# A change to a kernel

A Trainium2 kernel in Tile for eight cores. Each change is traced through the code before it is run; then its result is given, and at the end why.

## The inputs

From the reference program:

~~~python
kernel_name = 'mk_adj_preln_d4_adj_r2_f5057c'
~~~

The reference program's inputs, by name, type and shape, before any split over the cores:

~~~text
x: bfloat16 [4096, 128]
adj: bfloat16 [4096, 4096]
L0_gnn_W: bfloat16 [128, 256]
L0_gnn_b: bfloat16 [128]
L1_gnn_W: bfloat16 [128, 128]
L1_gnn_b: bfloat16 [128]
L2_gnn_W_msg: bfloat16 [128, 128]
L2_gnn_b_msg: bfloat16 [128]
L2_gnn_W_ih: bfloat16 [384, 128]
L2_gnn_W_hh: bfloat16 [384, 128]
L2_gnn_b_ih: bfloat16 [384]
L2_gnn_b_hh: bfloat16 [384]
L3_gnn_W1: bfloat16 [128, 128]
L3_gnn_b1: bfloat16 [128]
L3_gnn_W2: bfloat16 [128, 128]
L3_gnn_b2: bfloat16 [128]
~~~

## The kernel

This version passes the check below. Parts that the changes do not touch are left out, as marked.

~~~python
from contextlib import ExitStack, nullcontext
import concourse.bass as bass
from concourse import mybir
from concourse.masks import make_identity
F32 = mybir.dt.float32
BF16 = mybir.dt.bfloat16
FP16 = mybir.dt.float16
U16 = mybir.dt.uint16
U32 = mybir.dt.uint32
ALU = mybir.AluOpType
ACT = mybir.ActivationFunctionType
AX = mybir.AxisListType
GROUPS = [list(range(8))]
KEY_SHIFT = 2.0**-10
SQ_SCALE = 64.0
def input_shard_spec():
    rows = (("core_a", "core_b", "hbm"), None)
    return {"x": rows, "adj": rows}
def kernel(tc, ins, outs):
    nc = tc.nc
    out = outs[0]
    P = 128
    V, S, G, T = nc.vector, nc.scalar, nc.gpsimd, nc.tensor
    order = ExitStack()
    E = mybir.EngineType
    def manual(*engines):
        order.close()
        order.enter_context(tc.manual_schedule(engines=set(engines)))
    SYNC = mybir.DependencyInfo(mybir.DependencyClass.Sync, mybir.DependencyReason.DATA)
    with ExitStack() as es:
        es.enter_context(order)
        manual(E.PE)
        keep = es.enter_context(tc.sbuf_pool(name="keep", bufs=1))
        work = es.enter_context(tc.sbuf_pool(name="work", bufs=2))
        tiny = es.enter_context(tc.sbuf_pool(name="tiny", bufs=6))
        dram = es.enter_context(tc.tile_pool(name="dram", bufs=1, space=bass.MemoryType.DRAM))
        nat_es = ExitStack()
        nat = nat_es.enter_context(tc.sbuf_pool(name="nat", bufs=1, reuse_waits="tile"))
        x_bf = keep.tile([P, 4, P], BF16, name="x_bf")
        nc.sync.dma_start(out=x_bf[:], in_=ins["x"].rearrange("(p c) d -> p c d", c=4))
        adj_nat = [nat.tile([P, 4, 512], BF16, name=f"adj_nat{r}") for r in range(8)]
        adj_v = ins["adj"].rearrange("(p c) j -> p c j", c=4)
        def load(name, shape, src, eng=nc.sync):
            t = keep.tile(shape, BF16, name=name)
            eng.dma_start(out=t[:], in_=src)
            return t
        row = lambda n: ins[n].rearrange("(o d) -> o d", o=1)
        col = lambda n: ins[n].rearrange("(d o) -> d o", o=1)
        def load_adj(r, cs=slice(0, 4)):
            return nc.sync.dma_start(out=adj_nat[r][:, cs, :], in_=adj_v[:, cs, r * 512 : (r + 1) * 512])
# ... lines 51 to 54 left out
        ones = keep.tile([P, P], BF16, name="ones")
        V.memset(ones[:], 1.0)
        eps5 = keep.tile([P, 1], F32, name="eps5")
        V.memset(eps5[:], 1e-5)
        eps10 = keep.tile([P, 1], F32, name="eps10")
        V.memset(eps10[:], 1e-10)
        scr = keep.tile([P, 2], F32, name="scr")
        S.activation(out=scr[:, :1], in_=eps5[:], func=ACT.Abs_reciprocal_sqrt)
        mhp = keep.tile([P, 4], F32, name="mhp")
        V.memset(mhp[:], -0.5)
        ident = keep.tile([P, P], BF16, name="ident")
        make_identity(nc, ident[:])
        c32 = keep.tile([P, P], FP16, name="c32")
        V.memset(c32[:], 0.0)
        V.memset(c32[:32, :], SQ_SCALE / 32)
        V.memset(c32[32:33, :], SQ_SCALE)
        c32e = keep.tile([96, P], FP16, name="c32e")
# ... lines 72 to 74 left out
        mhalf = keep.tile([P, 33], F32, name="mhalf")
        V.memset(mhalf[:], -0.5 / SQ_SCALE)
        brow = keep.tile([2, 512], BF16, name="brow")
        V.memset(brow[:], 0.0)
        adjT = [keep.tile([P, 4, 512], BF16, name=f"adjT{r}") for r in range(8)]
        def rsqrt_act(dst, v, bias=0.0):
            S.activation(out=dst, in_=v, func=ACT.Abs_reciprocal_sqrt, bias=bias)
        def layer_norm(x, dst, extra=None, pool=False):
            n = len(x)
            st = tiny.tile([P, 4, 6], F32, name="st")
            mv = tiny.tile([P, 4, 2], F32, name="mv")
# ... lines 86 to 88 left out
            rs = tiny.tile([P, 4], F32, name="rs")
            if pool:
                ve = tiny.tile([P, 4], F32, name="ve")
# ... lines 92 to 95 left out
            xm = work.tile([P, 4, P], F32, name="xm", tag="xm")
# ... lines 97 to 105 left out
        def ln_stats(x):
            n = len(x)
            st = tiny.tile([P, 4, 6], F32, name="st")
            mv = tiny.tile([P, 4, 2], F32, name="mv")
# ... lines 110 to 113 left out
            rs = tiny.tile([P, 4], F32, name="rs")
            rsqrt_act(rs[:, :n], mv[:, :n, 1], eps5[:])
            xm = work.tile([P, 4, P], F32, name="xm", tag="xm")
# ... lines 117 to 119 left out
        def ln_out(stats, dst, extra=None):
            rs, xm = stats
            for c in range(len(dst)):
                if extra is None:
                    last = V.tensor_scalar(out=dst[c], in0=xm[:, c, :], scalar1=rs[:, c : c + 1], scalar2=None, op0=ALU.mult)
                else:
                    last = V.tensor_scalar(out=dst[c], in0=xm[:, c, :], scalar1=rs[:, c : c + 1], scalar2=extra[:, c : c + 1], op0=ALU.mult, op1=ALU.mult)
            return last
        h0 = keep.tile([P, 4, P], BF16, name="h0")
        h0_last, _ = layer_norm([x_bf[:, c, :] for c in range(4)], [h0[:, c, :] for c in range(4)])
        h_all0 = nat.tile([P, 8, 4, P], BF16, name="h_all0")
# ... lines 131 to 133 left out
        def after_h0(d):
            tc.add_manual_dep(d.ins, h0_last.ins.name, SYNC, reason="h0 first")
# ... lines 136 to 153 left out
        keys = [keep.tile([P, 4, 1024], F32, name=f"key{i}") for i in range(2)]
# ... lines 155 to 158 left out
        X_all = keep.tile([P, 4, 8, P], FP16, name="X_all")
        G.memset(X_all[:], 0.0)
        shifts = keep.tile([P, 7], U32, name="shifts")
        G.iota(shifts[:], [[1, 7]], base=5, channel_multiplier=0, allow_small_or_imprecise_dtypes=True)
        prow = keep.tile([P, 4], U32, name="prow")
        G.iota(prow[:], [[0, 4]], base=0, channel_multiplier=32, allow_small_or_imprecise_dtypes=True)
        bitm = keep.tile([P, 7], U32, name="bitm")
        G.memset(bitm[:], 1)
        m05 = keep.tile([P, 1], F32, name="m05")
        G.memset(m05[:], -0.5)
        m6 = keep.tile([P, 1], F32, name="m6")
        V.memset(m6[:], -6.0)
        codes0 = keep.tile([P, 4, 28], BF16, name="codes0")
        V.memset(codes0[:], 0.0)
        def bit_codes(dst, src):
            b = tiny.tile([P, 4, 7], U32, name="bits", bufs=2)
            V.tensor_tensor(out=b[:], in0=src.unsqueeze(2).to_broadcast([P, 4, 7]), in1=shifts[:].unsqueeze(1).to_broadcast([P, 4, 7]), op=ALU.logical_shift_right)
            V.tensor_scalar(out=b[:], in0=b[:], scalar1=1, scalar2=None, op0=ALU.bitwise_and)
            V.tensor_scalar(out=dst, in0=b[:], scalar1=2.0, scalar2=-1.0, op0=ALU.mult, op1=ALU.add)
        code32 = keep.tile([P, 32], F32, name="code32")
        G.iota(code32[:], [[1, 32]], base=0, channel_multiplier=0, allow_small_or_imprecise_dtypes=True)
        def agg_mm(ps, h, src, r, t, start, stop):
            T.matmul(ps[:], lhsT=src, rhs=adjT[r][:, t, h * 256 : (h + 1) * 256], start=start, stop=stop)
        def evac_T(ps, name):
            sb = work.tile([P, 256], BF16, name=name)
            S.copy(out=sb[:], in_=ps[:, :256])
            return sb
        waits = {}
        def send_half(cc, h, hall, src):
            with tc.issue_after(waits[id(cc)].ins) if h else nullcontext():
                incs = []
                for c in (2 * h, 2 * h + 1):
                    incs.append(cc.remote_dma_broadcast_einops(hall[:, c], src[:, c, :], remote_sem=cc.sems[c], repeat="R p d -> S p R d"))
                for c in (2 * h, 2 * h + 1):
                    waits[id(cc)] = cc.wait_inc(cc.sems[c], incs[c % 2], acquire=[hall[:, c]])
        def gathered(name, pool=keep):
            return pool.tile([P, 4, 8, P], BF16, name=name)
        x1 = keep.tile([P, 4, P], F32, name="x1")
        g1 = keep.tile([P, 4, P], BF16, name="g1")
        hA1 = gathered("hA1")
        rsum = keep.tile([P, 4], F32, name="rsum")
        dinv = keep.tile([P, 4], F32, name="dinv")
        dd = keep.tile([P, 4], F32, name="dd")
        sqrs = keep.tile([P, 4], F32, name="sqrs")
        top2 = keep.tile([P, 4, 32], F32, name="top2")
        wgT = keep.tile([P, 768], BF16, name="wgT")
        one1 = keep.tile([P, 1], F32, name="one1")
        V.memset(one1[:], 1.0)
        with tc.psum_pool(name="psF", bufs=1, reuse_waits="tile") as psF:
            aggs = [psF.tile([P, 256], F32, name=f"agg{h}") for h in range(2)]
            rp = psF.tile([P, 4], F32, name="rp")
            h0T = keep.tile([P, 512], BF16, name="h0T")
            w0T = keep.tile([P, 256], BF16, name="w0T")
            def transF(dst, srcs):
                pt = psF.tile([P, 512], BF16, name="ptw", tag="o", bufs=2)
                for i, s in enumerate(srcs):
                    T.transpose(pt[:, i * P : (i + 1) * P], s, ident[:])
                V.tensor_copy(out=dst, in_=pt[:, : len(srcs) * P])
            def TR(r):
                for tt in range(2):
                    pt = psF.tile([P, 2, 512], BF16, name="ptb", tag="ptb", bufs=3)
                    for t in range(2):
                        for c in range(4):
                            T.transpose(pt[:, t, c * P : (c + 1) * P], adj_nat[r][:, c, 2 * tt + t : 2 * tt + t + 4 * 127 + 1 : 4], ident[:])
                    (V.tensor_copy if tt == 0 else S.copy)(out=adjT[r][:, 2 * tt : 2 * tt + 2, :], in_=pt[:])
            def TR_half(r, h):
                for tt in range(2):
                    pt = psF.tile([P, 2, 256], BF16, name="pth", tag="ptb", bufs=3)
                    for t in range(2):
                        for i in range(2):
                            tq = 2 * tt + t
                            T.transpose(pt[:, t, i * P : (i + 1) * P], adj_nat[r][:, 2 * h + i, tq : tq + 4 * 127 + 1 : 4], ident[:])
                    (V.tensor_copy if tt == 0 else S.copy)(out=adjT[r][:, 2 * tt : 2 * tt + 2, h * 256 : (h + 1) * 256], in_=pt[:])
            def AG(r, hs=(0, 1)):
                for h in hs:
                    for t in range(4):
                        agg_mm(aggs[h], h, h_all0[:, r, t, :], r, t, r == 0 and t == 0, r == 7 and t == 3)
            def RS(r):
                for t in range(4):
                    for c in range(4):
                        T.matmul(rp[:, c : c + 1], lhsT=adjT[r][:, t, c * P : (c + 1) * P], rhs=ones[:, :1],
                                 start=(r == 0 and t == 0 and c == 0), stop=(r == 7 and t == 3), skip_group_check=True)
            os_ = []
            def o_pre(h):
                o = psF.tile([P, 2, P], F32, name="o", tag="o", bufs=2)
                T.matmul(o[:], lhsT=ones[:1, :], rhs=b0r[:].unsqueeze(1).to_broadcast([1, 2, P]), start=True, stop=True)
                for i in range(2):
                    c = 2 * h + i
                    T.matmul(o[:, i, :], lhsT=h0T[:, c * P : (c + 1) * P], rhs=w0T[:, :P], start=False, stop=False, skip_group_check=True)
                os_.append(o)
            aTs = [None, None]
            def o_fin(h):
                for i in range(2):
                    T.matmul(os_[h][:, i, :], lhsT=aTs[h][:, i * P : (i + 1) * P], rhs=w0T[:, P:], start=False, stop=True, skip_group_check=True)
            for i in range(24):
                pt = psF.tile([P, 512], F32, name="ptx", tag="ptb", bufs=3) if i % 8 == 0 else pt
# ... lines 255 to 275 left out
            def upd0(h):
                hs = slice(2 * h, 2 * h + 2)
                V.scalar_tensor_tensor(out=x1[:, hs, :], in0=os_[h][:], scalar=0.0, in1=x_bf[:, hs, :], op0=ALU.max, op1=ALU.add)
            with tc.collective(replica_groups=GROUPS, shared_outs=[hA1[:, c] for c in range(4)], sems=4) as cc:
# ... lines 280 to 286 left out
                ptg = psF.tile([P, 1024], BF16, name="ptg", tag="ptb", bufs=3)
                for i, t in enumerate([wih[:, g, :] for g in range(3)] + [whh[:, g, :] for g in range(3)]):
                    T.transpose(ptg[:, i * P : (i + 1) * P], t, ident[:])
                S.copy(out=wgT[:], in_=ptg[:, :768])
                ln = ln_stats([x1[:, 2 + i, :] for i in range(2)])
# ... lines 292 to 295 left out
        with tc.psum_pool(name="psum", bufs=2, reuse_waits="tile") as psum:
            def trans(dst, srcs, eng=V):
                pt = psum.tile([P, 1024], BF16, name="pt", tag="o")
                for i, s in enumerate(srcs):
                    T.transpose(pt[:, i * P : (i + 1) * P], s, ident[:])
                (V.tensor_copy if eng is V else S.copy)(out=dst, in_=pt[:, : len(srcs) * P])
            def aggregate(h_all, extra=None, hooks={}, post_jA=None, post_jAB=None):
                ps = [psum.tile([P, 256], F32, name=f"agg{h}", tag="agg") for h in range(2)]
# ... lines 304 to 320 left out
            def keep_warm(n, tag="o"):
                ws = psum.tile([P, 512], F32, name="ws", tag=tag)
                for i in range(n):
                    T.matmul(ws[:], lhsT=ident[:], rhs=adjT[i % 8][:, 0, :], start=True, stop=True)
            w1mT = keep.tile([P, 256], BF16, name="w1mT")
            def bcast_row(name, rw):
                pb = psum.tile([P, P], F32, name="pb", tag="o")
                T.matmul(pb[:], lhsT=ones[:1, :], rhs=rw, start=True, stop=True)
                t = keep.tile([P, P], F32, name=name)
                S.copy(out=t[:], in_=pb[:])
                return t
# ... lines 332 to 335 left out
            bmc = keep.tile([P, 1], F32, name="bmc")
            b31c = keep.tile([P, 1], F32, name="b31c")
            ctab = keep.tile([28, 4, P], BF16, name="ctab")
            def side_work():
                with tc.issue_after(l0_last.ins):
                    cnat = tiny.tile([P, 4, 7], BF16, name="cnat", bufs=1)
                    bit_codes(cnat[:], prow[:])
                    V.tensor_tensor(out=bitm[:], in0=bitm[:], in1=shifts[:], op=ALU.logical_shift_left)
                    for k in range(4):
                        V.tensor_copy(out=codes0[:, k, 7 * k : 7 * k + 7], in_=cnat[:, k, :])
                    V.tensor_copy(out=bmc[:], in_=bmc_bf[:])
                    V.tensor_copy(out=b31c[:], in_=b31c_bf[:])
            def side_work2():
                ptc = psum.tile([28, 4, P], BF16, name="ptc", tag="o")
                for k in range(4):
                    T.transpose(ptc[:, k, :], codes0[:, k, :], ident[:])
                S.copy(out=ctab[:], in_=ptc[:])
            def own_rows(ps, h):
                for i in range(2):
                    T.matmul(ps[:, i * P : (i + 1) * P], lhsT=g1[:, 2 * h + i, :], rhs=ident[:], start=False, stop=True, skip_group_check=True)
            aTl = {}
            o1 = {}
            def evacA(ps):
                aTl[0] = evac_T(ps[0], "aT")
            def dense1(h):
                o = psum.tile([P, 2, P], F32, name="o")
                for i in range(2):
                    T.matmul(o[:, i, :], lhsT=aTl[h][:, i * P : (i + 1) * P], rhs=w1mT[:, :P], start=True, stop=True)
                o1[h] = o
            agg1 = aggregate(hA1, own_rows, hooks={0: evacA, 4: lambda ps: dense1(0)}, post_jA=side_work)
            h2T = keep.tile([P, 512], BF16, name="h2T")
            def h2_trans(h):
                trans(h2T[:, h * 256 : (h + 1) * 256], [h2[:, 2 * h + i, :] for i in range(2)])
            x2 = keep.tile([P, 4, P], F32, name="x2")
            h2 = keep.tile([P, 4, P], BF16, name="h2")
            hA2 = gathered("hA2")
            hhs, sss = {}, {}
            def norm1_a(h):
                hh = work.tile([P, 2, P], F32, name="hh")
                for i in range(2):
                    c = 2 * h + i
                    V.scalar_tensor_tensor(out=hh[:, i, :], in0=o1[h][:, i, :], scalar=dinv[:, c : c + 1], in1=b1b[:], op0=ALU.mult, op1=ALU.add)
                hhs[h] = hh
            def norm1_b(h):
                sqs = work.tile([P, P], F32, name="sqs")
                ss = tiny.tile([P, 2], F32, name="ss")
                for i in range(2):
                    S.activation(out=sqs[:], in_=hhs[h][:, i, :], func=ACT.Square, accum_out=ss[:, i : i + 1])
                ssc = tiny.tile([P, 2], F32, name="ssc")
                V.tensor_scalar_max(out=ssc[:], in0=ss[:], scalar1=1e-24)
                rn = tiny.tile([P, 2], F32, name="rn")
                rsqrt_act(rn[:], ssc[:])
                for i in range(2):
                    c = 2 * h + i
                    V.scalar_tensor_tensor(out=x2[:, c, :], in0=hhs[h][:, i, :], scalar=rn[:, i : i + 1], in1=x1[:, c, :], op0=ALU.mult, op1=ALU.add)
# ... lines 391 to 408 left out
            def gate_pre(h):
                grz = psum.tile([P, 2, 2, P], F32, name="grz", tag="grz")
                gn = psum.tile([P, 2, 2, P], F32, name="gn", tag="gn")
# ... lines 412 to 415 left out
                for i in range(2):
                    c = 2 * h + i
                    lhsT = h2T[:, c * P : (c + 1) * P]
                    T.matmul(grz[:, :, i, :], lhsT=lhsT, rhs=wgT[:, 384:640], start=False, stop=False, skip_group_check=True)
                    T.matmul(gn[:, 1, i, :], lhsT=lhsT, rhs=wgT[:, 640:768], start=False, stop=False, skip_group_check=True)
                gates.append((grz, gn))
            dbc = keep.tile([P, 512], F32, name="dbc")
            def dbc_mm():
                for h in range(2):
                    dbp = psum.tile([P, 256], F32, name="dbp", tag="o")
                    for i in range(2):
                        dg, dgl = dgs[2 * h + i]
                        T.matmul(dbp[:, i * P : (i + 1) * P], lhsT=ones[:], rhs=dg[:], start=True, stop=False)
                        T.matmul(dbp[:, i * P : (i + 1) * P], lhsT=ones[:], rhs=dgl[:], start=False, stop=True)
                    S.copy(out=dbc[:, h * 256 : (h + 1) * 256], in_=dbp[:])
            msg = {}
            def msg_mm(h):
                mT = psum.tile([P, 256], F32, name="mT", tag="o")
                T.matmul(mT[:], lhsT=w1mT[:, P:], rhs=aTl[h][:], start=True, stop=True)
                msgT = work.tile([P, 256], BF16, name="msgT")
                S.activation(out=msgT[:], in_=mT[:], func=ACT.Relu, bias=bmc[:])
                msg[h] = msgT
            def gate_mm(h):
                grz, gn = gates[h]
                for i in range(2):
                    T.matmul(grz[:, :, i, :], lhsT=msg[h][:, i * P : (i + 1) * P], rhs=wgT[:, 0:256], start=False, stop=True, skip_group_check=True)
                for i in range(2):
                    T.matmul(gn[:, 0, i, :], lhsT=msg[h][:, i * P : (i + 1) * P], rhs=wgT[:, 256:384], start=False, stop=True, skip_group_check=True)
            gate_pre(0)
            rg, zg, zn, nn, u1 = {}, {}, {}, {}, {}
            def gru_gates(h):
                grz = gates[h][0]
                rg[h] = work.tile([P, 2, P], F32, name="rg")
                S.activation(out=rg[h][:], in_=grz[:, 0], func=ACT.Sigmoid)
                zg[h] = work.tile([P, 2, P], F32, name="zg")
                S.activation(out=zg[h][:], in_=grz[:, 1], func=ACT.Sigmoid)
                zn[h] = work.tile([P, 2, P], F32, name="zn")
                S.activation(out=zn[h][:], in_=grz[:, 1], func=ACT.Sigmoid, scale=-1.0)
                nn[h] = work.tile([P, 2, P], F32, name="nn")
                u1[h] = work.tile([P, 2, P], F32, name="u1")
            def gru_t(h):
                V.tensor_tensor(out=rg[h][:], in0=rg[h][:], in1=gates[h][1][:, 1], op=ALU.mult)
            def gru_t2(h):
                V.tensor_tensor(out=rg[h][:], in0=rg[h][:], in1=gates[h][1][:, 0], op=ALU.add)
            def gru_n(h):
                return S.activation(out=nn[h][:], in_=rg[h][:], func=ACT.Tanh)
            def gru_u(h, eng):
                hs = slice(2 * h, 2 * h + 2)
                eng.tensor_tensor(out=u1[h][:], in0=zg[h][:], in1=h2[:, hs, :], op=ALU.mult)
                eng.tensor_tensor(out=u1[h][:], in0=u1[h][:], in1=x2[:, hs, :], op=ALU.add)
            def gru_x(h):
                hs = slice(2 * h, 2 * h + 2)
                V.tensor_mul(out=nn[h][:], in0=nn[h][:], in1=zn[h][:])
                V.tensor_add(out=x3[:, hs, :], in0=nn[h][:], in1=u1[h][:])
            stats = {}
            def ln3_stats(h):
                st = tiny.tile([P, 4, 6], F32, name="st")
                mv = tiny.tile([P, 4, 2], F32, name="mv")
# ... lines 474 to 477 left out
                rs = tiny.tile([P, 4], F32, name="rs")
                ve = tiny.tile([P, 4], F32, name="ve")
                V.tensor_scalar_add(out=ve[:, :2], in0=mv[:, :2, 1], scalar1=1e-5)
                G.tensor_tensor(out=rs[:, :2], in0=ve[:, :2], in1=mhp[:, :2], op=ALU.pow)
                xm = work.tile([P, 4, P], F32, name="xm", tag="xm")
# ... lines 483 to 485 left out
            def ln3_out(h):
                rs, xm = stats[h]
                for i in range(2):
                    c = 2 * h + i
                    last = V.tensor_scalar(out=g3[:, c, :], in0=xm[:, i, :], scalar1=rs[:, i : i + 1], scalar2=dd[:, c : c + 1], op0=ALU.mult, op1=ALU.mult)
                return last
            x3 = keep.tile([P, 4, P], F32, name="x3")
            g3 = keep.tile([P, 4, P], BF16, name="g3")
            hA3 = gathered("hA3")
            def gates_A(ps):
                gate_mm(0)
                gru_gates(0)
                gate_pre(1)
            def between():
                h2_trans(1)
                side_work2()
# ... lines 502 to 504 left out
            for c in range(4):
                dgf = work.tile([P, P], F32, name="dgf")
                V.tensor_scalar_mul(out=dgf[:], in0=ident[:], scalar1=dd[:, c : c + 1])
                dg = keep.tile([P, P], BF16, name=f"dg{c}")
                V.tensor_copy(out=dg[:], in_=dgf[:])
                dgl = keep.tile([P, P], BF16, name=f"dgl{c}")
                V.tensor_sub(out=dgl[:], in0=dgf[:], in1=dg[:])
                dgs.append((dg, dgl))
            with tc.collective(replica_groups=GROUPS, shared_outs=[hA3[:, c] for c in range(4)], sems=4) as cc:
# ... lines 514 to 517 left out
                aTl[1] = work.tile([P, 256], BF16, name="aT")
# ... lines 519 to 539 left out
            tab = dram.tile([4096, P], BF16, name="tab")
            tab_v = tab[:].rearrange("(p c r) d -> p c r d", p=P, c=4)
            for h, dep in ((0, g3_last), (1, w3)):
                d = nc.sync.dma_start(out=tab_v[:, 2 * h : 2 * h + 2], in_=hA3[:, 2 * h : 2 * h + 2])
                tc.add_manual_dep(d.ins, dep.ins.name, SYNC, reason="behind the second half's exchange")
            zT = keep.tile([P, 2, 256], BF16, name="zT")
            X = keep.tile([33, 2, 256], FP16, name="X")
            nsq = keep.tile([P, 4], F32, name="nsq")
            z_all = gathered("z_all")
            zsqs, zf, xrs, sps = {}, {}, {}, {}
            def z_evac(ps, h):
                aT = work.tile([P, 256], BF16, name="aT")
                V.tensor_tensor(out=aT[:], in0=ps[h][:], in1=dbc[:, h * 256 : (h + 1) * 256], op=ALU.mult)
                aTl[h] = aT
            def z_mm(h):
                zp = psum.tile([P, 256], F32, name="zp", tag="o")
                T.matmul(zp[:], lhsT=w31[:], rhs=aTl[h][:], start=True, stop=True)
                zf[h] = work.tile([P, 256], F32, name="zf")
                S.activation(out=zf[h][:], in_=zp[:], func=ACT.Identity, bias=b31c[:])
            def z_out(h):
                V.scalar_tensor_tensor(out=zT[:, h, :], in0=zf[h][:], scalar=0.1, in1=zf[h][:], op0=ALU.mult, op1=ALU.max)
                zsq = work.tile([P, 256], F32, name="zsq")
                S.activation(out=zsq[:], in_=zT[:, h, :], func=ACT.Square)
                zsqs[h] = zsq
            def own_z(c):
                return zT[:].rearrange("p h d -> p (h d)")[:, c * P : (c + 1) * P]
            def half_z(pd, c, j, k, first=True):
                T.matmul(pd, lhsT=own_z(c), rhs=z_all[:, j, 4 * k : 4 * k + 4, :], start=first, stop=not first)
            def half_x(pd, j, k):
                T.matmul(pd, lhsT=c32e[:], rhs=X_all[:96, j, 4 * k : 4 * k + 4, :], start=False, stop=True)
            def half_x2(pd, j, k, first):
                rows = slice(64 * k, 64 * k + 64)
                T.matmul(pd, lhsT=c32[rows, :], rhs=X_all[rows, j, 4 * k : 4 * k + 4, :], start=first, stop=not first)
            def dup_x(j):
                nc.sync.dma_start(out=X_all[64:97, j, 4:8, :], in_=X_all[0:33, j, 4:8, :])
            def key_hi(c, j):
                return keys[c % 2][:, j, :].bitcast(FP16).rearrange("p (n two) -> p n two", two=2)[:, :, 1]
            def key_out(dst, pd, c):
                S.activation(out=dst, in_=pd, func=ACT.Identity, scale=2.0, bias=nsq[:, c : c + 1])
            def key_max(c, j):
                V.max(out=top2[:, c, 8 * j : 8 * j + 8], in_=keys[c % 2][:, j, :])
            def sq_mm(h):
                sp = psum.tile([33, 256], F32, name="sp", tag="o")
                T.matmul(sp[:], lhsT=mhalf[:], rhs=zsqs[h][:], start=True, stop=True)
                sps[h] = sp
            def sq_a(h):
                V.tensor_copy(out=X[:, h, :], in_=sps[h][:])
            def sq_b(h):
                V.tensor_sub(out=X[32:33, h, :], in0=sps[h][32:33, :], in1=X[32:33, h, :])
            sqcs = {}
            def own_sq_mm(h):
                sqcs[h] = psum.tile([P, 2], F32, name="sqc", tag="o")
                for i in range(2):
                    T.matmul(sqcs[h][:, i : i + 1], lhsT=zsqs[h][:, i * P : (i + 1) * P], rhs=mhalf[:, :1], start=True, stop=True)
            def own_sq(h):
                V.tensor_scalar(out=nsq[:, 2 * h : 2 * h + 2], in0=sqcs[h][:], scalar1=2.0 * SQ_SCALE, scalar2=-KEY_SHIFT, op0=ALU.mult, op1=ALU.add)
            with tc.collective(replica_groups=GROUPS, shared_outs=[z_all[:, c] for c in range(4)] + [X_all[:33, c] for c in range(4)], sems=8) as cc:
                def tx(dst, src, h, k):
                    zi = src[:].rearrange("p h (c d) -> p (h c) d", c=2)
                    return [cc.remote_dma_broadcast_einops(dst[: src.shape[0], c], zi[:, c], remote_sem=cc.sems[k + c], repeat="R p d -> S p R d") for c in (2 * h, 2 * h + 1)]
                def wt(dst, h, k, incs):
                    for c in (2 * h, 2 * h + 1):
                        w = cc.wait_inc(cc.sems[k + c], incs[c % 2], acquire=[dst[:33, c] if dst is X_all else dst[:, c]])
                    return w
                def zA(ps):
                    z_mm(0)
# ... lines 606 to 617 left out
                early = [[psum.tile([P, 512], F32, name="pd0", tag=t) for t in ("grz", "gn")] for u in range(2)]
                def early_z(u):
                    for k in range(2):
                        half_z(early[u][k][:], 0, u, k)
                def early_x(u):
                    for k in range(2):
                        half_x(early[u][k][:], u, k)
                        key_out(key_hi(0, u)[:, k * 512 : (k + 1) * 512], early[u][k][:], 0)
# ... lines 626 to 632 left out
                sq_a(1)
                sq_b(1)
                with tc.issue_after(w.ins):
                    i3 = tx(X_all, X, 1, 4)
                    w = wt(z_all, 1, 0, i1)
                    w = wt(X_all, 1, 4, i3)
                early_z(1)
                early_x(1)
                dup_x(0); dup_x(1)
                key_max(0, 0)
                own_sq_mm(1)
                own_sq(1)
                key_max(0, 1)
            x3b = keep.tile([P, 4, P], F32, name="x3b")
            for c in range(4):
                d = G.tensor_tensor(out=x3b[:, c, :], in0=x3[:, c, :], in1=side["b2b"][:], op=ALU.add)
                tc.add_manual_dep(d.ins, g3_last.ins.name, SYNC, reason="behind layer 3's features")
        nat_es.close()
        late = es.enter_context(tc.sbuf_pool(name="late", bufs=1, reuse_waits="tile"))
        top = keep.tile([P, 4, 8], F32, name="top")
        idx = keep.tile([P, 4, 4], U32, name="idx")
        qi = keep.tile([P, 4, 4], U32, name="qi")
        mask = late.tile([P, 16, 32], F32, name="mask")
        ohT = late.tile([P, 16, P], BF16, name="ohT")
        gk = [[late.tile([P, P], BF16, name=f"gk{c}_{k}") for k in range(4)] for c in range(4)]
        sw = keep.tile([P, 16], F32, name="sw")
        de = keep.tile([P, 4], F32, name="de")
        ratio = keep.tile([P, 4], F32, name="ratio")
        rat_all = keep.tile([P, 4, 8], F32, name="rat_all")
        ratA = keep.tile([P, 8, 2], F32, name="ratA")
        g4 = keep.tile([P, 4, P], BF16, name="g4")
        rinv = keep.tile([P, 4], F32, name="rinv")
        G.tensor_tensor(out=rinv[:], in0=dd[:], in1=dd[:], op=ALU.mult)
        hA4 = gathered("hA4", late)
        sdiag = late.tile([P, 16, P], BF16, name="sdiag")
        y = late.tile([P, 4, P], BF16, name="y")
        y_all = [late.tile([P, 8, 2, P], BF16, name=f"y_all{h}") for h in range(2)]
        ratio_bf = keep.tile([P, 4, 8], BF16, name="ratio_bf")
        manual(E.PE, E.DVE, E.Activation, E.Pool)
        with tc.psum_pool(name="psD", bufs=3, reuse_waits="tile") as psD:
            agg4b = [psD.tile([P, 512], F32, name=f"agg4{h}", tag=f"agg4{h}", bufs=1) for h in range(2)]
            agg4 = [t[:, :256] for t in agg4b]
            def unit(c, j):
                pd = psD.tile([P, 2, 512], F32, name="pd")
                if c == 0:
                    for k in range(2):
                        half_z(pd[:, k, :], c, j, k)
                    for k in range(2):
                        half_x(pd[:, k, :], j, k)
                else:
                    z_first = j % 2 == 0
                    if z_first:
                        for k in range(2):
                            half_z(pd[:, k, :], c, j, k)
                    for k in range(2):
                        half_x2(pd[:, k, :], j, k, not z_first)
                    if not z_first:
                        for k in range(2):
                            half_z(pd[:, k, :], c, j, k, False)
                key_out(key_hi(c, j), pd[:].rearrange("p a b -> p (a b)"), c)
            def top_(c):
                V.max(out=top[:, c, :], in_=top2[:, c, :])
            def idx_(c, eng=G):
                eng.tensor_copy(out=idx[:, c, :], in_=top[:, c, :].bitcast(U16).rearrange("p (k two) -> p k two", two=2)[:, :4, 0])
            def keep_warm4(n):
                spare = psD.tile([P, 512], F32, name="spare", tag="pd")
                for i in range(n):
                    T.matmul(spare[:], lhsT=ident[:], rhs=adjT[i % 8][:, 0, :], start=True, stop=True)
            def gather(c, k):
                G.indirect_dma_start(
                    out=gk[c][k][:], out_offset=None, in_=tab[:],
                    in_offset=bass.IndirectOffsetOnAxis(ap=idx[:, c, k : k + 1], axis=0),
                )
            code = {}
            bt = late.tile([P, 4, 4, 7], U32, name="bt")
            def bits(c):
                V.tensor_tensor(out=bt[:, c], in0=idx[:, c, :].unsqueeze(2).to_broadcast([P, 4, 7]), in1=bitm[:].unsqueeze(1).to_broadcast([P, 4, 7]), op=ALU.bitwise_and)
            def code_(c):
                code[c] = late.tile([P, 4, 7], BF16, name=f"code{c}")
                S.activation(out=code[c][:], in_=bt[:, c], func=ACT.Sign, bias=m05[:])
            def code_v1(c):
                code[c] = late.tile([P, 4, 7], BF16, name=f"code{c}")
                V.tensor_scalar(out=code[c][:], in0=bt[:, c], scalar1=0, scalar2=None, op0=ALU.is_gt)
            def code_v2(c):
                V.tensor_scalar(out=code[c][:], in0=code[c][:], scalar1=2.0, scalar2=-1.0, op0=ALU.mult, op1=ALU.add)
            def mask_q():
                V.tensor_scalar(out=qi[:], in0=idx[:], scalar1=31, scalar2=None, op0=ALU.bitwise_and)
            def mask_h(h):
                V.tensor_tensor(
                    out=mask[:, 8 * h : 8 * h + 8, :],
                    in0=code32[:].unsqueeze(1).to_broadcast([P, 8, 32]),
                    in1=qi[:, 2 * h : 2 * h + 2, :].rearrange("p c k -> p (c k)").unsqueeze(2).to_broadcast([P, 8, 32]),
                    op=ALU.is_equal,
                )
            codeT = {}
            poT = {}
            def onehot_T1a(c):
                poT[c] = psD.tile([28, P], BF16, name="po", tag="pd")
                T.transpose(poT[c][:], code[c][:].rearrange("p k b -> p (k b)"), ident[:])
            def onehot_T1b(c, eng=S):
                codeT[c] = late.tile([28, P], BF16, name=f"codeT{c}")
                if eng is S:
                    S.copy(out=codeT[c][:], in_=poT[c][:])
                else:
                    V.tensor_copy(out=codeT[c][:], in_=poT[c][:])
            po2 = {}
            def onehot_T2a(c):
                po2[c] = psD.tile([P, 4, P], F32, name="po", tag="pd")
                for k in range(4):
                    T.matmul(po2[c][:, k, :], lhsT=ctab[:, k, :], rhs=codeT[c][:], start=True, stop=True)
            def onehot_T2b(c, eng=S):
                if eng is S:
                    S.activation(out=ohT[:, c * 4 : (c + 1) * 4, :], in_=po2[c][:], func=ACT.Relu, bias=m6[:])
                else:
                    V.tensor_scalar(out=ohT[:, c * 4 : (c + 1) * 4, :], in0=po2[c][:], scalar1=-6.0, scalar2=0.0, op0=ALU.add, op1=ALU.max)
            d2 = tiny.tile([P, 16], F32, name="d2", bufs=1)
            rs2 = tiny.tile([P, 4], F32, name="rs2", bufs=1)
            def d2v(c0, n):
                return d2[:, 4 * c0 : 4 * (c0 + n)]
            def d2_a(c0, n, eng=G):
                topv = top[:, c0 : c0 + n, :].bitcast(FP16).rearrange("p c (k two) -> p c k two", two=2)[:, :, :4, 1]
                eng.tensor_scalar(out=d2v(c0, n).rearrange("p (c k) -> p c k", c=n), in0=topv, scalar1=KEY_SHIFT, scalar2=0.0, op0=ALU.add, op1=ALU.min)
            def d2_b(c0, n, eng=G):
                eng.tensor_scalar(out=d2v(c0, n), in0=d2v(c0, n), scalar1=-65504.0, scalar2=None, op0=ALU.max)
            def weights(c0, n):
                cs = slice(c0, c0 + n)
                dv = d2[:, 4 * c0 : 4 * (c0 + n)]
                S.activation(out=dv, in_=dv, func=ACT.Ln, scale=-1.0, bias=eps10[:])
                S.activation(out=dv, in_=dv, func=ACT.Exp, scale=0.5)
                for c in range(c0, c0 + n):
                    S.activation(out=sw[:, 4 * c : 4 * c + 4], in_=d2[:, 4 * c : 4 * c + 4], func=ACT.Exp, scale=-0.5, accum_out=rs2[:, c : c + 1])
                for c in range(c0, c0 + n):
                    S.activation(out=rs2[:, c : c + 1], in_=rs2[:, c : c + 1], func=ACT.Ln, scale=rinv[:, c : c + 1], bias=one1[:])
                S.activation(out=ratio[:, cs], in_=rs2[:, cs], func=ACT.Exp, scale=-0.5)
            def weights_a(c):
                dv = d2[:, 4 * c : 4 * c + 4]
                S.activation(out=dv, in_=dv, func=ACT.Ln, scale=-1.0, bias=eps10[:])
            def weights_b(c):
                dv = d2[:, 4 * c : 4 * c + 4]
                S.activation(out=dv, in_=dv, func=ACT.Exp, scale=0.5)
                S.activation(out=sw[:, 4 * c : 4 * c + 4], in_=dv, func=ACT.Exp, scale=-0.5, accum_out=rs2[:, c : c + 1])
            def weights_c(c):
                S.activation(out=rs2[:, c : c + 1], in_=rs2[:, c : c + 1], func=ACT.Ln, scale=rinv[:, c : c + 1], bias=one1[:])
                S.activation(out=ratio[:, c : c + 1], in_=rs2[:, c : c + 1], func=ACT.Exp, scale=-0.5)
            def scale_own(c, eng=V):
                if eng is S:
                    S.mul(out=g4[:, c, :], in_=g3[:, c, :], mul=ratio[:, c : c + 1])
                else:
                    eng.tensor_scalar_mul(out=g4[:, c, :], in0=g3[:, c, :], scalar1=ratio[:, c : c + 1])
            def agg4_mm(h, src, r, t, start, stop):
                T.matmul(agg4[h], lhsT=src, rhs=adjT[r][:, t, h * 256 : (h + 1) * 256], start=start, stop=stop)
            def lap2(h, c, lo=0, hi=8):
                for r in range(lo, hi):
                    agg4_mm(h, hA4[:, c, r, :], r, c, c == 0 and r == 0, c == 3 and r == 7)
            with tc.collective(replica_groups=GROUPS, shared_outs=[ratA[:], rat_all[:, 2], rat_all[:, 3]] + [hA4[:, c] for c in range(4)], sems=7) as cc:
                def tx_g4(c):
                    return cc.remote_dma_broadcast_einops(hA4[:, c], g4[:, c, :], remote_sem=cc.sems[c], repeat="R p d -> S p R d")
                def tx_r(dst, src, k, pat):
                    return cc.remote_dma_broadcast_einops(dst, src, remote_sem=cc.sems[k], repeat=pat)
                units = [(c, j) for c in range(4) for j in range(4)]
                for n, (c, j) in enumerate(units):
                    if n >= 2:
                        unit(c, j)
                        key_max(c, j)
                    if (c, j) in ((0, 2), (0, 3)):
                        dup_x(j)
                    if n == 3:
                        top_(0); idx_(0); d2_a(0, 1); d2_b(0, 1)
                        for k in range(4):
                            gather(0, k)
                    elif n == 4:
                        bits(0)
                    elif n == 6:
                        weights_a(0)
                    elif n == 7:
                        weights_b(0)
                        top_(1)
                    elif n == 8:
                        weights_c(0)
                        scale_own(0, S)
                        gi = [tx_g4(0)]
                        idx_(1); d2_a(1, 1); d2_b(1, 1)
                        for k in range(2):
                            gather(1, k)
                    elif n == 9:
                        bits(1)
                        code_(0)
                    elif n == 11:
                        weights(1, 1)
                        scale_own(1, S)
                        rA = tx_r(ratA[:], ratio[:, 0:2], 4, "R p c -> S p R c")
                        gi.append(tx_g4(1))
                        gather(1, 2)
                        code_(1)
                        top_(2); idx_(2); d2_a(2, 1); d2_b(2, 1)
                        gather(1, 3); gather(2, 0)
                        cc.wait_inc(cc.sems[0], gi[0], acquire=[hA4[:, 0]])
                        cc.wait_inc(cc.sems[4], rA, acquire=[ratA[:]])
                        cc.wait_inc(cc.sems[1], gi[1], acquire=[hA4[:, 1]])
                        gather(2, 1); gather(2, 2)
                    elif n == 12:
                        bits(2)
                    elif n == 13:
                        lap2(0, 0)
                    elif n == 14:
                        weights_a(2)
                        lap2(1, 0)
                onehot_T1a(0); onehot_T1a(1)
                weights_b(2)
                onehot_T1b(0); onehot_T1b(1)
                weights_c(2)
                scale_own(2, S)
                code_(2)
                r2 = tx_r(rat_all[:, 2], ratio[:, 2:3], 5, "R p c -> S p (R c)")
                gi.append(tx_g4(2))
                gather(2, 3)
                top_(3); d2_a(3, 1, V); idx_(3, V); d2_b(3, 1, V); bits(3)
                code_v1(3)
                gather(3, 0)
                cc.wait_inc(cc.sems[5], r2, acquire=[rat_all[:, 2]])
                cc.wait_inc(cc.sems[2], gi[2], acquire=[hA4[:, 2]])
                lap2(0, 1)
                onehot_T2a(0); onehot_T2a(1)
                onehot_T2b(0)
                lap2(1, 1)
                onehot_T1a(2)
                keep_warm4(3)
                weights(3, 1)
                scale_own(3, S)
                r3 = tx_r(rat_all[:, 3], ratio[:, 3:4], 6, "R p c -> S p (R c)")
                onehot_T2b(1, V)
                code_v2(3)
                onehot_T1b(2, V)
                lap2(0, 2)
                onehot_T1a(3)
                onehot_T2a(2)
                mask_q(); mask_h(0)
                onehot_T1b(3, V)
                lap2(1, 2, 0, 4)
                onehot_T2a(3)
                onehot_T2b(2); onehot_T2b(3)
                lap2(1, 2, 4, 8)
                gi.append(tx_g4(3))
                gather(3, 1)
                mask_h(1)
                V.tensor_copy(out=ratio_bf[:, 0:2, :].rearrange("p c r -> p r c"), in_=ratA[:])
                V.tensor_copy(out=ratio_bf[:, 2], in_=rat_all[:, 2])
                cc.wait_inc(cc.sems[6], r3, acquire=[rat_all[:, 3]])
                gather(3, 2)
                cc.wait_inc(cc.sems[3], gi[3], acquire=[hA4[:, 3]])
                gather(3, 3)
            V.tensor_copy(out=ratio_bf[:, 3], in_=rat_all[:, 3])
            prs = {}
            def pr_(h):
                prs[h] = psD.tile([P, 8, 32], F32, name="pr", tag="pd")
                for k in range(8):
                    T.matmul(prs[h][:, k, :], lhsT=ohT[:, 8 * h + k, :], rhs=ratio_bf[:].rearrange("p c r -> p (c r)"), start=True, stop=True)
            pr_(0)
            pr_(1)
            sel = late.tile([P, 16, 32], F32, name="sel")
            wv = keep.tile([P, 16], F32, name="wv")
            def sel_(h):
                hs = slice(8 * h, 8 * h + 8)
                V.tensor_tensor(out=sel[:, hs, :], in0=prs[h][:], in1=mask[:, hs, :], op=ALU.mult)
            def wv_a(h):
                hs = slice(8 * h, 8 * h + 8)
                V.tensor_reduce(out=wv[:, hs], in_=sel[:, hs, :], axis=AX.X, op=ALU.add)
            def wv_b(h):
                hs = slice(8 * h, 8 * h + 8)
                V.tensor_mul(out=wv[:, hs], in0=wv[:, hs], in1=sw[:, hs])
            def diag_(c):
                for i in range(4 * c, 4 * c + 4):
                    if i == 13:
                        G.tensor_scalar_mul(out=sdiag[:, i, :], in0=ident[:], scalar1=wv[:, i : i + 1])
                    elif i % 8 in (2, 5, 7) or i == 15:
                        S.mul(out=sdiag[:, i, :], in_=ident[:], mul=wv[:, i : i + 1])
                    else:
                        V.tensor_scalar_mul(out=sdiag[:, i, :], in0=ident[:], scalar1=wv[:, i : i + 1])
            def near(c):
                h, i = divmod(c, 2)
                for k in range(4):
                    T.matmul(agg4b[h][:, i * P : (i + 1) * P], lhsT=gk[c][k][:], rhs=sdiag[:, c * 4 + k, :], start=False, stop=True, skip_group_check=True)
            def o4_mm(c):
                h, i = divmod(c, 2)
                o = psD.tile([P, P], F32, name="o4", tag="pd")
                T.matmul(o[:], lhsT=aTl[h][:, i * P : (i + 1) * P], rhs=w32[:], start=True, stop=True)
                V.scalar_tensor_tensor(out=y[:, c, :], in0=o[:], scalar=de[:, c : c + 1], in1=x3b[:, c, :], op0=ALU.mult, op1=ALU.add)
            with tc.collective(replica_groups=GROUPS, shared_outs=[t[:] for t in y_all], sems=2) as cc:
                def tx_y(h):
                    return cc.remote_dma_broadcast_einops(y_all[h][:], y[:, 2 * h : 2 * h + 2, :], remote_sem=cc.sems[h], repeat="R p c d -> S p R c d")
                sel_(0); sel_(1); wv_a(0)
                V.tensor_mul(out=de[:], in0=ratio[:], in1=dd[:])
                wv_b(0)
                diag_(0); diag_(1)
                wv_a(1)
                lap2(0, 3)
                lap2(1, 3, 0, 4)
                near(0); near(1)
                aTl[0] = evac_T(agg4b[0], "aT")
                wv_b(1)
                diag_(2)
                lap2(1, 3, 4, 8)
                o4_mm(0); o4_mm(1)
                i0 = tx_y(0)
                diag_(3)
                near(2); near(3)
                aTl[1] = evac_T(agg4b[1], "aT")
                o4_mm(2); o4_mm(3)
                i1 = tx_y(1)
                cc.wait_inc(cc.sems[0], i0, acquire=[y_all[0][:]])
                cc.wait_inc(cc.sems[1], i1, acquire=[y_all[1][:]])
            for h in range(2):
                nc.sync.dma_start(out=out.rearrange("(r p c) d -> p r c d", r=8, c=4)[:, :, 2 * h : 2 * h + 2, :], in_=y_all[h][:])
~~~

## The check

Each version is built for the chip and then run in the instruction-level simulator with its race detector on. The run must end, and the outputs must be finite and agree with the reference within bounds. A version can fail by a data race, a semaphore race, a deadlock, NaN or inf, wrong values, a read of memory that it has not written, or a refusal by the build. The simulator fills memory that was never written with NaN and refuses most reads of bytes that still belong to an earlier tile. Tile gives a tile its slot at its first write; tiles of one tag take their slots in the order in which the code first writes them, while other ready work may be reordered; a deadlock over slots is found when the kernel is built. The race detector takes semaphore waits and drains, with what follows from them, as order. Queue order serves between TensorE's matmuls and transposes, except in the row-tile case below; on another engine it does not order a compute instruction's write after an earlier compute instruction's read, whatever the distance. It also counts as data races, when nothing orders them, two engines on one PSUM bank and 32-partition quadrant, reads included; two matmuls from different row tiles of one tiling mode into one bank and quadrant; and two Pool instructions in which different Q7 cores both read or both write the same 16 partitions, the cores being counted from each operand's start partition. A wait on an engine's compute instruction covers its earlier compute instructions. Most reads of SBUF or PSUM bytes last written under another tensor's name are refused, padding included.

## Change 1, to the kernel above

~~~diff
--- before.py
+++ after.py
@@ -668,6 +668,8 @@
         y = late.tile([P, 4, P], BF16, name="y")
         y_all = [late.tile([P, 8, 2, P], BF16, name=f"y_all{h}") for h in range(2)]
         ratio_bf = keep.tile([P, 4, 8], BF16, name="ratio_bf")
+        zeros = keep.tile([P, P], BF16, name="zeros")
+        G.memset(zeros[:], 0.0)
         manual(E.PE, E.DVE, E.Activation, E.Pool)
         with tc.psum_pool(name="psD", bufs=3, reuse_waits="tile") as psD:
             agg4b = [psD.tile([P, 512], F32, name=f"agg4{h}", tag=f"agg4{h}", bufs=1) for h in range(2)]
@@ -694,10 +696,9 @@
                 V.max(out=top[:, c, :], in_=top2[:, c, :])
             def idx_(c, eng=G):
                 eng.tensor_copy(out=idx[:, c, :], in_=top[:, c, :].bitcast(U16).rearrange("p (k two) -> p k two", two=2)[:, :4, 0])
-            def keep_warm4(n):
-                spare = psD.tile([P, 512], F32, name="spare", tag="pd")
+            def keep_warm4(h, n):
                 for i in range(n):
-                    T.matmul(spare[:], lhsT=ident[:], rhs=adjT[i % 8][:, 0, :], start=True, stop=True)
+                    T.matmul(agg4[h], lhsT=zeros[:], rhs=adjT[i % 8][:, 0, :256], start=False, stop=False)
             def gather(c, k):
                 G.indirect_dma_start(
                     out=gk[c][k][:], out_offset=None, in_=tab[:],
@@ -767,12 +768,15 @@
             def weights_a(c):
                 dv = d2[:, 4 * c : 4 * c + 4]
                 S.activation(out=dv, in_=dv, func=ACT.Ln, scale=-1.0, bias=eps10[:])
-            def weights_b(c):
+            def weights_b1(c):
                 dv = d2[:, 4 * c : 4 * c + 4]
                 S.activation(out=dv, in_=dv, func=ACT.Exp, scale=0.5)
+            def weights_b2(c):
+                dv = d2[:, 4 * c : 4 * c + 4]
                 S.activation(out=sw[:, 4 * c : 4 * c + 4], in_=dv, func=ACT.Exp, scale=-0.5, accum_out=rs2[:, c : c + 1])
-            def weights_c(c):
+            def weights_c1(c):
                 S.activation(out=rs2[:, c : c + 1], in_=rs2[:, c : c + 1], func=ACT.Ln, scale=rinv[:, c : c + 1], bias=one1[:])
+            def weights_c2(c):
                 S.activation(out=ratio[:, c : c + 1], in_=rs2[:, c : c + 1], func=ACT.Exp, scale=-0.5)
             def scale_own(c, eng=V):
                 if eng is S:
@@ -805,43 +809,57 @@
                     elif n == 6:
                         weights_a(0)
                     elif n == 7:
-                        weights_b(0)
+                        weights_b1(0)
                         top_(1)
                     elif n == 8:
-                        weights_c(0)
-                        scale_own(0, S)
-                        gi = [tx_g4(0)]
+                        weights_b2(0)
+                    elif n == 9:
+                        weights_c1(0)
                         idx_(1); d2_a(1, 1); d2_b(1, 1)
+                        bits(1)
                         for k in range(2):
                             gather(1, k)
-                    elif n == 9:
-                        bits(1)
-                        code_(0)
+                    elif n == 10:
+                        weights_c2(0)
+                        scale_own(0, G)
+                        gi = [tx_g4(0)]
                     elif n == 11:
-                        weights(1, 1)
-                        scale_own(1, S)
+                        weights_a(1)
+                        weights_b1(1)
+                        gather(1, 2)
+                        top_(2); idx_(2); d2_a(2, 1); d2_b(2, 1)
+                    elif n == 12:
+                        weights_b2(1)
+                        bits(2)
+                        gather(1, 3)
+                    elif n == 13:
+                        weights_c1(1)
+                        weights_c2(1)
+                        scale_own(1, G)
                         rA = tx_r(ratA[:], ratio[:, 0:2], 4, "R p c -> S p R c")
                         gi.append(tx_g4(1))
-                        gather(1, 2)
-                        code_(1)
-                        top_(2); idx_(2); d2_a(2, 1); d2_b(2, 1)
-                        gather(1, 3); gather(2, 0)
+                        lap2(0, 0)
+                        gather(2, 0)
                         cc.wait_inc(cc.sems[0], gi[0], acquire=[hA4[:, 0]])
                         cc.wait_inc(cc.sems[4], rA, acquire=[ratA[:]])
                         cc.wait_inc(cc.sems[1], gi[1], acquire=[hA4[:, 1]])
                         gather(2, 1); gather(2, 2)
-                    elif n == 12:
-                        bits(2)
-                    elif n == 13:
-                        lap2(0, 0)
                     elif n == 14:
                         weights_a(2)
                         lap2(1, 0)
-                onehot_T1a(0); onehot_T1a(1)
-                weights_b(2)
-                onehot_T1b(0); onehot_T1b(1)
-                weights_c(2)
+                weights_b1(2)
+                code_(0)
+                weights_b2(2)
+                code_(1)
+                weights_c1(2)
+                keep_warm4(0, 2)
+                onehot_T1a(0)
+                lap2(0, 1)
+                onehot_T1a(1)
+                weights_c2(2)
+                onehot_T1b(0)
                 scale_own(2, S)
+                onehot_T1b(1)
                 code_(2)
                 r2 = tx_r(rat_all[:, 2], ratio[:, 2:3], 5, "R p c -> S p (R c)")
                 gi.append(tx_g4(2))
@@ -851,27 +869,26 @@
                 gather(3, 0)
                 cc.wait_inc(cc.sems[5], r2, acquire=[rat_all[:, 2]])
                 cc.wait_inc(cc.sems[2], gi[2], acquire=[hA4[:, 2]])
-                lap2(0, 1)
+                lap2(1, 1, 0, 4)
                 onehot_T2a(0); onehot_T2a(1)
                 onehot_T2b(0)
-                lap2(1, 1)
+                lap2(1, 1, 4, 8)
+                keep_warm4(1, 2)
                 onehot_T1a(2)
-                keep_warm4(3)
                 weights(3, 1)
                 scale_own(3, S)
                 r3 = tx_r(rat_all[:, 3], ratio[:, 3:4], 6, "R p c -> S p (R c)")
                 onehot_T2b(1, V)
                 code_v2(3)
                 onehot_T1b(2, V)
-                lap2(0, 2)
+                keep_warm4(1, 2)
                 onehot_T1a(3)
-                onehot_T2a(2)
                 mask_q(); mask_h(0)
                 onehot_T1b(3, V)
-                lap2(1, 2, 0, 4)
-                onehot_T2a(3)
+                lap2(0, 2)
+                onehot_T2a(2); onehot_T2a(3)
+                lap2(1, 2)
                 onehot_T2b(2); onehot_T2b(3)
-                lap2(1, 2, 4, 8)
                 gi.append(tx_g4(3))
                 gather(3, 1)
                 mask_h(1)
@@ -902,9 +919,7 @@
                 V.tensor_mul(out=wv[:, hs], in0=wv[:, hs], in1=sw[:, hs])
             def diag_(c):
                 for i in range(4 * c, 4 * c + 4):
-                    if i == 13:
-                        G.tensor_scalar_mul(out=sdiag[:, i, :], in0=ident[:], scalar1=wv[:, i : i + 1])
-                    elif i % 8 in (2, 5, 7) or i == 15:
+                    if i in (2, 5, 7, 10, 13, 14):
                         S.mul(out=sdiag[:, i, :], in_=ident[:], mul=wv[:, i : i + 1])
                     else:
                         V.tensor_scalar_mul(out=sdiag[:, i, :], in0=ident[:], scalar1=wv[:, i : i + 1])
@@ -930,11 +945,10 @@
                 near(0); near(1)
                 aTl[0] = evac_T(agg4b[0], "aT")
                 wv_b(1)
-                diag_(2)
+                diag_(2); diag_(3)
                 lap2(1, 3, 4, 8)
                 o4_mm(0); o4_mm(1)
                 i0 = tx_y(0)
-                diag_(3)
                 near(2); near(3)
                 aTl[1] = evac_T(agg4b[1], "aT")
                 o4_mm(2); o4_mm(3)
~~~

### Trace

1. Hunks in order.
   - `zeros` [P,P] BF16 in `keep`, with `G.memset`.
   - `keep_warm4(h, n)` writes `agg4[h]` instead of a `spare` tile of tag `pd`.
   - `weights_b` and `weights_c` are split into b1/b2 and c1/c2.
   - The unit loop is re-spread: weights for c=0 at n=7 to 10, for c=1 at n=11 to 13; `scale_own` goes to Pool; `bits(1)`, `bits(2)`, the gathers and `code_` move; `lap2(0, 0)` now stands inside the n==13 branch, where the three `cc.wait_inc` lines also move.
   - The tail interleaves `lap2`, `keep_warm4` and the one-hot steps differently.
   - `diag_` moves i=13 from Pool to ScalarE, and i=10, 13, 14 set the new split; `diag_(3)` moves earlier.

2. `zeros`: 128 x 2 = 256 bytes per partition, written by `G.memset` before its first read. The last `keep_warm4` argument is `rhs=adjT[i % 8][:, 0, :256]`, written in layer 0. Do zeros of a matmul harm the sum? The product is 0 for finite adjT, and BF16 stationary and moving operands are legal. The first call, `keep_warm4(0, 2)`, follows `lap2(0, 0)`, whose first matmul has start=True; `keep_warm4(1, 2)` follows `lap2(1, 1)`. The bits for these columns are then set, so 0 is added. Both calls lie before `lap2(h, 3)` with stop=True. The sums are unchanged.

3. PSUM slots: a `pd` unit takes [P,2,512] F32 = 4096 bytes = 2 banks; 3 slots give 6 banks, and agg40 and agg41 one each, 8 in all. Dropping `spare` only removes a user of the tag. Tail order of `pd` tiles: T1a(0), T1a(1), T2a(0), T2a(1), T1a(2), T1a(3), T2a(2), T2a(3). T2a(1) needs T1a(0)'s slot, freed by `onehot_T1b(0)`, written earlier. T1a(2) needs the slot of T2a(0) or an earlier one; `onehot_T2b(0)` precedes it. T1a(3) follows `onehot_T2b(1, V)`. T2a(2) and T2a(3) follow `onehot_T1b(2, V)` and `onehot_T1b(3, V)`. No slot cycle appears in these lines.

4. The weights split: for c=0, `weights_a` at 6, b1 at 7, b2 at 8, c1 at 9, c2 at 10, then `scale_own(0, G)`. All d2 and rs2 writes keep their order on ScalarE, and Tile tracks the dependencies. `scale_own(0, G)` reads `g3`, `ratio` and writes `g4`, all SBUF, so Pool may do it. For c=1, a and b1 at 11, b2 at 12, c1 and c2 at 13, before `rA` sends `ratio[:, 0:2]`; ratio column 0 came at n=10.

5. Indices: `idx_(1)` at n=9 precedes `bits(1)` and `gather(1, 0)`; `top_(1)` ran at n=7, after key_max(1,3) at n=7. `top_(2)` at n=11 follows key_max(2,3), which is unit 11. `bits(2)` at 12 follows `idx_(2)`. `code_(0)` and `code_(1)` come after the loop, before `onehot_T1a(0)` and `onehot_T1a(1)`. These close.

6. The moved waits, n==13. The code in order is `scale_own(1, G)`, `rA = tx_r(...)`, `gi.append(tx_g4(1))`, `lap2(0, 0)`, `gather(2, 0)`, then `cc.wait_inc(cc.sems[0], gi[0], acquire=[hA4[:, 0]])`. Formerly the wait stood at n==11 and `lap2(0, 0)` at n==13. What does `lap2(0, 0)` read? It runs r=0 to 7 with c=0: `agg4_mm(0, hA4[:, 0, r, :], r, 0, ...)`, so hA4[:, 0, 0, :] to hA4[:, 0, 7, :], the bytes that eight cores broadcast with `tx_g4(0)`. The only line that hands those bytes to a local reader is the wait on sems[0], and it comes after all eight matmuls in program order.

7. Does some other line order the read after arrival? Tile derives read-after-write from program order. With the wait later, the wait's acquire becomes a write after the read, so the wait is held behind the matmuls rather than the reverse. The local `tx_g4(0)` at n=10 could at most order this core's send; arrival of the seven other rows is known only by sems[0]. No earlier wait in this collective exists: the moved group is the first. PE queue order gives nothing about remote DMA. The suspicion stands.

8. Has the data landed by then in practice? The PE can run ahead: unit 13 needs a `pd` slot released by unit 10's `key_out`. On ScalarE that `key_out` precedes `weights_c2(0)`, which precedes `scale_own(0, G)` on Pool, then the send. After the slot is free, unit 13 issues 4 matmuls of 512 columns, near 0.9 µs. The send needs a ScalarE step, a Pool step, and a DMA whose fixed cost the Trainium skill puts near 2 µs. So the PE may read hA4[:, 0] before every row has arrived, on the expected timing.

9. What is in those bytes? hA4 is `gathered("hA4", late)`, and `late` opens after `nat_es.close()`, so it lies in space that adj_nat and h_all0 may have used. Nothing printed writes hA4 locally before. The read finds either bytes last written under an earlier tile's name or bytes never written; both are refused. Should a row have landed, the remote write and the read are unordered, a data race.

10. The rest: `lap2(0, 1)`, `lap2(1, 0)` and later laps stand after their waits; `lap2(0, 2)` follows the wait on sems[2]. `diag_` reads wv columns: `diag_(3)` needs columns 12 to 15, written by `wv_b(1)` just before. ScalarE and VectorE take disjoint `sdiag` rows. Nothing further there.

11. Weighing: the one fault is `lap2(0, 0)` ahead of the wait on sems[0]. It is certain in program order. By the timing of step 8 it is met as a read of bytes not yet written under hA4, before the later remote write can be set against it as a race. The forecast is failure by such a read, with a data race as the nearest alternative.

Verdict before the run: it reads memory that it has not written, or goes out of bounds (chance of passing: 5 in 100).

### Result

The version read memory that it had not written, or went out of bounds.

~~~text
concourse.bass_interp.WorkerFailure: Worker process crashed during simulation: 2 (exit code 1), 8 (exit code 1)
Worker 2 raised RuntimeError: Attempt to read data for sbuf tensor hA4_1339 (id: 194) accessed memory that's potentially conflicting with
- adj_nat2_114 (line 41, id: 9)
(The other workers' errors are in this exception's `raised`, and on stderr.)
~~~

## Trying a fix

Steps 6 and 9 found this. Worker 2's refused read is of `hA4_1339` (id 194), whose bytes still belong to `adj_nat2_114` (line 41, id 9). `lap2(0, 0)` must follow the declaration on `cc.sems[0]`; moving it there leaves sends and waits in place.

~~~diff
--- before.py
+++ after.py
@@ -839,5 +839,4 @@
                         rA = tx_r(ratA[:], ratio[:, 0:2], 4, "R p c -> S p R c")
                         gi.append(tx_g4(1))
-                        lap2(0, 0)
                         gather(2, 0)
                         cc.wait_inc(cc.sems[0], gi[0], acquire=[hA4[:, 0]])
@@ -845,4 +844,5 @@
                         cc.wait_inc(cc.sems[1], gi[1], acquire=[hA4[:, 1]])
                         gather(2, 1); gather(2, 2)
+                        lap2(0, 0)
                     elif n == 14:
                         weights_a(2)
~~~

With the declaration on `cc.sems[0]` before it, `lap2(0, 0)` waits for all eight rows. TensorE then holds units 14 and 15 until they arrive, but the send at n==10 needs neither unit, so no cycle across cores appears. The accumulation still starts before `keep_warm4(0, 2)`. The remaining risk is a fault hidden in the reordered tail; its `pd` slots and later waits recount as sound. Chance of passing: 88 in 100.

The patched version passed the check.

The run confirms the cause and the forecast: with `lap2(0, 0)` below the declarations the check passes, though the patched version was not run on a chip. The patch cures the fault and keeps the rest of the change. TensorE may stand at this lap before units 14 and 15. Placing it after `unit(c, j)` in the n==14 branch would also order the read and let unit 14 go first; no run tested that.

## Why change 1 failed

By a settled point of the tools, `cc.wait_inc` as written here executes nothing where it stands; of this core's accesses to the buffers in `acquire=`, only those written after it wait for the count. Before the change its lines stood at n==11 and `lap2(0, 0)` at n==13, so the lap was held.

A chip could be harmed too: with no semaphore wait the matmuls can multiply old adjacency data as features. This was not run on a chip.

The trace in hindsight. The forecast was right, and step 6 decided it. The message settles the doubt of step 9 between never written bytes and an earlier tile's in favour of the latter. It bears out the early read of step 8 for worker 2 only, and does not show that no row at all had arrived: a core that runs ahead may send its row earlier.

Step 7 is false in "the wait is held behind the matmuls": `cc.wait_inc` as written here executes nothing, and of the accesses to the acquired buffers only later ones wait.

Step 3 is true in its order but loose about which line frees which slot. Taken in turn over three slots, T1a(2) reuses T1a(1)'s slot, which `onehot_T1b(1)` frees, and T1a(3) reuses T2a(0)'s, which `onehot_T2b(0)` frees. T2a(2) reuses T2a(1)'s, which `onehot_T2b(1, V)` frees, and T2a(3) reuses T1a(2)'s, which `onehot_T1b(2, V)` frees. Each release is written earlier, so the conclusion of no slot cycle stands, and the patched version built and passed.

Smaller slips do not touch the verdict. Step 1 says that `bits(1)` and `bits(2)` move, but they stay in the n==9 and n==12 branches. In `diag_`, i=10 was already on ScalarE; i=13 and i=14 are new there, and i=15 goes to VectorE. Step 2 speaks of two `keep_warm4` calls, but there are three: `keep_warm4(1, 2)` stands twice, both times after `lap2(1, 1)`, so its conclusion holds. Step 4 is too wide in "All d2 and rs2 writes": `d2_a` and `d2_b` write `d2` on Pool, or on VectorE for c=3.

To carry over. When a change moves a read of a gathered buffer or its `cc.wait_inc`, check that every read of the bytes in `acquire=` that needs the peers' data is written after that call, since only later accesses wait for the count.
